# Attention phase tidy-up: the mask-build semaphore, the projection halves, and weight load and rounding statements

A Trainium2 kernel in raw Bass, reviewed for correctness before it was run.

## The reference

~~~python
import numpy as np
import jax
import jax.numpy as jnp
def _softmax(x, axis=-1):
    return jax.nn.softmax(x, axis=axis)
def _gelu(x):
    return jax.nn.gelu(x, approximate=True)
def _silu(x):
    return jax.nn.silu(x)
def _sigmoid(x):
    return jax.nn.sigmoid(x)
def _layernorm(x, axis=-1, eps=1e-05):
    m = jnp.mean(x, axis=axis, keepdims=True)
    v = jnp.var(x, axis=axis, keepdims=True)
    return (x - m) / jnp.sqrt(v + eps)
def _scatter_add(tgt, idx, src, axis=0):
    return tgt.at[idx].add(src)
def _segment_sum(src, seg, n):
    return jax.ops.segment_sum(src, seg, n)
kernel_name = 'mk_flamingo_gated_d1_seqx_r2_c5b1e1'
def setup_inputs(seed: int=0):
    np.random.seed(seed)
    _w = jnp.asarray
    def _rec_inputs():
        import jax
        import jax.numpy as jnp
        _rk = jax.random.key(seed)
        x = -0.0002928 + 1 * jax.random.normal(jax.random.fold_in(_rk, 1), (32, 256, 512), jnp.float32)
        _lenS = 256 - jax.random.randint(jax.random.fold_in(_rk, 7), (32,), 0, max(1, 256 // 4) + 1, jnp.int32)
        _lenS2 = 256 - jax.random.randint(jax.random.fold_in(_rk, 8), (32,), 0, max(1, 256 // 4) + 1, jnp.int32)
        _ctx_1024P = jax.random.normal(jax.random.fold_in(_rk, 11), (32, 16, 512), jnp.float32)
        _ctx_1024c = jax.random.dirichlet(jax.random.fold_in(_rk, 511), 0.3 * jnp.ones((16,), jnp.float32), (32, 256))
        _ctx_1024t = jnp.einsum('bsk,bkd->bsd', _ctx_1024c, _ctx_1024P)
        _ctx_1024t = _ctx_1024t * jax.lax.rsqrt(jnp.mean(jnp.square(_ctx_1024t)) + 1e-12) * 0.953939
        ctx_1024 = -1.39393e-06 + 0.999914 * (_ctx_1024t + 0.3 * jax.random.normal(jax.random.fold_in(_rk, 611), (32, 256, 512), jnp.float32))
        _validS = jnp.arange(256)[None, :] < _lenS[:, None]
        _validS2 = jnp.arange(256)[None, :] < _lenS2[:, None]
        _causal = jnp.tril(jnp.ones((256, 256), dtype=bool))
        mask_BxS2_if1 = jnp.where(jnp.ones((32, 256), dtype=bool), 1, 0).astype(jnp.int32)
        _g = jax.random.normal(jax.random.fold_in(_rk, 9001), (2, 1), jnp.float32)
        _g = jnp.sign(_g) * jnp.maximum(jnp.abs(_g), 1.0) + (_g == 0) * 1.0
        g_xattn = _g[0]
        g_ffn = _g[1]
        return (x, ctx_1024, mask_BxS2_if1, g_xattn, g_ffn)
    x, ctx_1024, mask_BxS2_if1, g_xattn, g_ffn = _rec_inputs()
    def _L0_xattn_setup():
        import jax, jax.numpy as jnp
        import numpy as np
        D_MODEL = 512
        N_HEADS = 16
        HEAD_DIM = D_MODEL // N_HEADS
        ROPE_BASE = 10000.0
        def apply_rope(x):
            b, s, h, d = x.shape
            h_half = d // 2
            theta = 1.0 / ROPE_BASE ** (jnp.arange(0, d, 2, dtype=jnp.float32) / d)
            idx_theta = jnp.arange(s, dtype=jnp.float32)[:, None] * theta[None, :]
            cos = jnp.cos(idx_theta)[None, :, None, :]
            sin = jnp.sin(idx_theta)[None, :, None, :]
            xs = x.reshape(b, s, h, h_half, 2)
            x0, x1 = (xs[..., 0], xs[..., 1])
            out = jnp.stack((x0 * cos - x1 * sin, x1 * cos + x0 * sin), axis=-1)
            return out.reshape(b, s, h, d)
        key = jax.random.key(seed)
        ks = jax.random.split(key, 8)
        B, S, D = (2, 1024, D_MODEL)
        scale = 0.02
        return {'Q': jax.random.normal(ks[0], (B, S, D), dtype=jnp.float32), 'K': jax.random.normal(ks[1], (B, S, D), dtype=jnp.float32), 'V': jax.random.normal(ks[2], (B, S, D), dtype=jnp.float32), 'attention_mask': jnp.ones((B, S), dtype=jnp.int32), 'Wq': jax.random.normal(ks[3], (D, D), dtype=jnp.float32) * scale, 'Wk': jax.random.normal(ks[4], (D, D), dtype=jnp.float32) * scale, 'Wv': jax.random.normal(ks[5], (D, D), dtype=jnp.float32) * scale, 'Wo': jax.random.normal(ks[6], (D, D), dtype=jnp.float32) * scale, 'bo': jax.random.normal(ks[7], (D,), dtype=jnp.float32) * scale}
    _L0_xattn_all = _L0_xattn_setup()
    _L0_xattn_in = {k: v for k, v in _L0_xattn_all.items() if k in ('Wq', 'Wk', 'Wv', 'Wo', 'bo')}
    del _L0_xattn_all
    def _L0_ffn_setup():
        import jax, jax.numpy as jnp
        import numpy as np
        DIM = 512
        HIDDEN = 1536
        SCALE = 1.0 / 127.0
        def _dequant(w_int, dtype):
            return w_int.astype(dtype) * jnp.asarray(SCALE, dtype)
        key = jax.random.key(seed)
        k_x, k_g, k_u, k_d = jax.random.split(key, 4)
        x = jax.random.normal(k_x, (4, 1024, DIM), dtype=jnp.float32)
        w_gate = jax.random.randint(k_g, (HIDDEN, DIM), -127, 128, dtype=jnp.int32)
        w_up = jax.random.randint(k_u, (HIDDEN, DIM), -127, 128, dtype=jnp.int32)
        w_down = jax.random.randint(k_d, (DIM, HIDDEN), -127, 128, dtype=jnp.int32)
        return {'x': x, 'w_gate': w_gate, 'w_up': w_up, 'w_down': w_down}
    _L0_ffn_all = _L0_ffn_setup()
    _L0_ffn_in = {k: v for k, v in _L0_ffn_all.items() if k in ('w_gate', 'w_up', 'w_down')}
    del _L0_ffn_all
    return {'x': x, 'ctx_1024': ctx_1024, 'mask_BxS2_if1': mask_BxS2_if1, 'g_xattn': g_xattn, 'g_ffn': g_ffn, 'L0_xattn_Wq': _L0_xattn_in['Wq'], 'L0_xattn_Wk': _L0_xattn_in['Wk'], 'L0_xattn_Wv': _L0_xattn_in['Wv'], 'L0_xattn_Wo': _L0_xattn_in['Wo'], 'L0_xattn_bo': _L0_xattn_in['bo'], 'L0_ffn_w_gate': _L0_ffn_in['w_gate'], 'L0_ffn_w_up': _L0_ffn_in['w_up'], 'L0_ffn_w_down': _L0_ffn_in['w_down']}
def reference(x, ctx_1024, mask_BxS2_if1, g_xattn, g_ffn, L0_xattn_Wq, L0_xattn_Wk, L0_xattn_Wv, L0_xattn_Wo, L0_xattn_bo, L0_ffn_w_gate, L0_ffn_w_up, L0_ffn_w_down):
    import jax
    import jax.numpy as jnp
    def _L0_xattn_ref(Q, K, V, attention_mask, Wq, Wk, Wv, Wo, bo):
        import jax, jax.numpy as jnp
        import numpy as np
        D_MODEL = 512
        N_HEADS = 16
        HEAD_DIM = D_MODEL // N_HEADS
        ROPE_BASE = 10000.0
        def apply_rope(x):
            b, s, h, d = x.shape
            h_half = d // 2
            theta = 1.0 / ROPE_BASE ** (jnp.arange(0, d, 2, dtype=jnp.float32) / d)
            idx_theta = jnp.arange(s, dtype=jnp.float32)[:, None] * theta[None, :]
            cos = jnp.cos(idx_theta)[None, :, None, :]
            sin = jnp.sin(idx_theta)[None, :, None, :]
            xs = x.reshape(b, s, h, h_half, 2)
            x0, x1 = (xs[..., 0], xs[..., 1])
            out = jnp.stack((x0 * cos - x1 * sin, x1 * cos + x0 * sin), axis=-1)
            return out.reshape(b, s, h, d)
        b, s, d = Q.shape
        q = (Q @ Wq.T).reshape(b, s, N_HEADS, HEAD_DIM)
        k = (K @ Wk.T).reshape(b, s, N_HEADS, HEAD_DIM)
        v = (V @ Wv.T).reshape(b, s, N_HEADS, HEAD_DIM)
        q = apply_rope(q)
        k = apply_rope(k)
        scores = jnp.einsum('bnhd,bmhd->bhnm', q, k) / jnp.sqrt(jnp.float32(HEAD_DIM))
        pad = (attention_mask != 0)[:, None, None, :]
        scores = jnp.where(pad, scores, -jnp.inf)
        causal = jnp.tril(jnp.ones((s, s), dtype=bool))[None, None]
        scores = jnp.where(causal, scores, -jnp.inf)
        attn = jax.nn.softmax(scores, axis=-1)
        out = jnp.einsum('bhnm,bmhd->bnhd', attn, v).reshape(b, s, d)
        return out @ Wo.T + bo
    def _L0_ffn_ref(x, w_gate, w_up, w_down):
        import jax, jax.numpy as jnp
        import numpy as np
        DIM = 512
        HIDDEN = 1536
        SCALE = 1.0 / 127.0
        def _dequant(w_int, dtype):
            return w_int.astype(dtype) * jnp.asarray(SCALE, dtype)
        wg = _dequant(w_gate, x.dtype)
        wu = _dequant(w_up, x.dtype)
        wd = _dequant(w_down, x.dtype)
        gate = jnp.einsum('bsd,hd->bsh', x, wg)
        up = jnp.einsum('bsd,hd->bsh', x, wu)
        h = jax.nn.silu(gate) * up
        return jnp.einsum('bsh,dh->bsd', h, wd)
    x = x + jnp.tanh(g_xattn[0]) * _L0_xattn_ref(_layernorm(x, axis=-1), ctx_1024, ctx_1024, mask_BxS2_if1, L0_xattn_Wq, L0_xattn_Wk, L0_xattn_Wv, L0_xattn_Wo, L0_xattn_bo)
    x = x + jnp.tanh(g_ffn[0]) * _L0_ffn_ref(_layernorm(x, axis=-1), L0_ffn_w_gate, L0_ffn_w_up, L0_ffn_w_down)
    return x
_drawn_inputs = setup_inputs
def setup_inputs(seed=0):
    import zlib
    import numpy as np
    out = dict(_drawn_inputs(seed))
    spreads = {}
    factors = {'L0_xattn_Wq': 7.552, 'L0_xattn_Wk': 7.536, 'L0_xattn_bo': 2.679}
    for name, (base, spread) in spreads.items():
        noise = np.random.default_rng([zlib.crc32(name.encode()), seed]).standard_normal(out[name].shape)
        drawn = base * np.exp(spread * noise) if base else spread * noise
        out[name] = jnp.asarray(drawn.astype(out[name].dtype))
    for name, factor in factors.items():
        out[name] = (out[name] * factor).astype(out[name].dtype)
    return out
~~~

## The kernel before

This version passed the check below.

Parts that the change does not touch are left out, as marked.

~~~python
import math
from contextlib import ExitStack
import numpy as np
import concourse.bass as bass
from concourse import mybir
F32 = mybir.dt.float32
F32R = mybir.dt.float32r
I32 = mybir.dt.int32
ALU = mybir.AluOpType
ACT = mybir.ActivationFunctionType
AX = mybir.AxisListType
P = 128
B, S, D = 32, 256, 512
H, DH = 16, 32
HID = 1536
TT = S // P
KT = D // P
HG = P // DH
HT = HID // P
EPS = 1e-5
SCALE = 1.0 / math.sqrt(DH)
DEQ = float(np.float32(1.0 / 127.0))
STACK = 3 * DH
STACK_DMAS = 3 * HG
ROPE_BASE = 10000.0
BIG = 1.0e30
# ... lines 27 to 55 left out
def attention_phase(nc, x, ctx_t, mask, g_xattn, wq_t, wk_t, wv_t, wo_t, bo, cos, sin, causal, ident, x2_dram):
    with ExitStack() as ctx:
        def sb(name, shape, dt=F32):
            return ctx.enter_context(nc.sbuf_tensor(name, shape, dt))
        def pb(name):
            return ctx.enter_context(nc.psum_tensor(name, [P, 512], F32))
        def sem(name):
            return ctx.enter_context(nc.semaphore(name))
        weights = {"k": wk_t, "q": wq_t, "v": wv_t, "o": wo_t}
        w_hi = {n: sb(f"w{n}_hi", [P, KT, D], F32R) for n in weights}
        w_lo = {n: sb(f"w{n}_lo", [P, KT, D], F32R) for n in weights}
        identity = sb("identity", [P, P])
        cos_sb = sb("cos_sb", [P, TT, DH])
        sin_sb = sb("sin_sb", [P, TT, DH])
        causal_sb = sb("causal_sb", [P, 3 * P])
        gate = sb("gate", [P, 1])
        gate_bo = sb("gate_bo", [P, D])
# ... lines 73 to 96 left out
        v_sb = sb("v_sb", [P, 2, TT, D])
        w_stage = [room[:, :, :, :].rearrange("p a b n -> p (a b) n") for room in (v_sb, res_room)]
        mask_int = sb("mask_int", [P, S], I32)
        pad = sb("pad", [P, S])
        mask_sb = sb("mask_sb", [P, 2, 3 * P])
        prob = sb("prob", [P, 4, 3 * P])
        neg_max = sb("neg_max", [P, 4, TT])
        row_sum = sb("row_sum", [P, 4, TT])
        row_rcp = sb("row_rcp", [P, 4, TT])
        probt = sb("probt", [P, 2, 3 * P])
        ot_hi = sb("ot_hi", [P, KT, S], F32R)
        ot_lo = sb("ot_lo", [P, KT, S], F32R)
        proj_ps = [pb(f"proj_ps{t}") for t in range(TT)]
        tr_ps = pb("tr_ps")
        score_ps = [pb(f"score_ps{n}") for n in range(2)]
        probt_ps = pb("probt_ps")
        out_ps = [pb(f"out_ps{n}") for n in range(2)]
        consts_loaded = sem("consts_loaded")
        weight_loaded = [sem(f"w{n}_loaded") for n in weights]
        weight_rounded = sem("weight_rounded")
        weight_split = sem("weight_split")
        gate_ready = sem("gate_ready")
        gate_bo_ready = sem("gate_bo_ready")
        half_ready = sem("half_ready")
        x_loaded = sem("x_loaded")
        ctx_loaded = sem("ctx_loaded")
        mask_loaded = sem("mask_loaded")
        ctx_rounded = sem("ctx_rounded")
        ctx_split = sem("ctx_split")
        res_loaded = sem("res_loaded")
        res_ready = sem("res_ready")
        stats_ready = sem("stats_ready")
        moments_ready = sem("moments_ready")
        var_ready = sem("var_ready")
        rstd_ready = sem("rstd_ready")
        shift_ready = sem("shift_ready")
        xn_ready = sem("xn_ready")
        pad_ready = sem("pad_ready")
        mask_ready = sem("mask_ready")
        projected = {n: sem(f"{n}_projected") for n in "qkvo"}
        transposed = {n: sem(f"{n}_transposed") for n in "xqk"}
        rounded = {n: sem(f"{n}_rounded") for n in "xqk"}
        split = {n: sem(f"{n}_split") for n in "xqk"}
        rope_read = {n: sem(f"{n}_rope_read") for n in "qk"}
        rope_added = {n: sem(f"{n}_rope_added") for n in "qk"}
        k_stacked = sem("k_stacked")
        q_stacked = [sem(f"q_stacked{u}") for u in range(2)]
        v_copied = sem("v_copied")
        scored = sem("scored")
        masked = sem("masked")
        exp_done = sem("exp_done")
        rcp_done = sem("rcp_done")
        normed = sem("normed")
        prob_transposed = sem("prob_transposed")
        probt_copied = sem("probt_copied")
        pv_done = sem("pv_done")
        out_rounded = sem("out_rounded")
        out_split = sem("out_split")
        out_half_read = sem("out_half_read")
        x2_ready = sem("x2_ready")
        x2_stored = sem("x2_stored")
        CONSTS = 6
        block = ctx.enter_context(nc.Block())
        @block.sync
        def _(sp):
            for dst, src in ((identity, ident), (cos_sb, cos), (sin_sb, sin), (causal_sb, causal)):
                sp.dma_start(dst[:], src).then_inc(consts_loaded, 16)
            sp.dma_start(gate[:, :], g_xattn.to_broadcast([P, 1])).then_inc(consts_loaded, 16)
            sp.dma_start(gate_bo[:, :], bo.to_broadcast([P, D])).then_inc(consts_loaded, 16)
            def load_weight(n):
                if n >= 2:
                    sp.wait_ge(weight_split, n - 1)
                sp.dma_start(w_stage[n % 2], list(weights.values())[n].rearrange("(k p) n -> p k n", p=P)).then_inc(weight_loaded[n], 16)
            def load_x(b):
                if b.exists:
                    tokens = x[b.row].rearrange("(t p) d -> p t d", p=P)
                    sp.wait_ge(xn_ready, b.count(TT, 0))
                    sp.dma_start(x_raw[:, :, :], tokens).then_inc(x_loaded, 16)
            def load_residual(b):
                if b.exists:
                    tokens = x[b.row].rearrange("(t p) d -> p t d", p=P)
                    sp.wait_ge(x2_stored, b.count(16, 0))
                    sp.dma_start(x_res[:, :, :], tokens).then_inc(res_loaded, 16)
            def load_ctx(b):
                if b.exists:
                    features = ctx_t[b.row].rearrange("(k p) s -> p k s", p=P)
                    sp.wait_ge(ctx_split, b.count(1, 0))
                    sp.dma_start(ctx_raw[:, :, :], features).then_inc(ctx_loaded, 16)
            def load_mask(b):
                if b.exists:
                    keys = mask[bass.ds(b.row, 1), :].to_broadcast([P, S])
                    sp.wait_ge(pad_ready, b.count(1, 0))
                    sp.dma_start(mask_int[:, :], keys).then_inc(mask_loaded, 16)
            def stack_k(b):
                if b.exists:
                    sp.wait_ge(split["k"], b.count(2, 2))
                    dst = k_stack[:, b.c, :, :].rearrange("r (t q) s -> r t q s", q=HG)
                    for block_no, src in enumerate((kt_hi, kt_lo, kt_hi)):
                        for q in range(HG):
                            sp.dma_start(dst[block_no * DH:(block_no + 1) * DH, :, q, :].bitcast(F32),
                                         src[q * DH:(q + 1) * DH, :, :].bitcast(F32)).then_inc(k_stacked, 16)
            def stack_q(b, u):
                if b.exists:
                    if u == 0:
                        sp.wait_ge(split["q"], b.count(2, 2))
# ... lines 202 to 223 left out
            body(Batch(-1, 0))
            for n in range(1, len(weights)):
                load_weight(n)
            body(Batch(-1, 1))
# ... lines 228 to 231 left out
        def _(pool):
# ... lines 233 to 240 left out
            def inverse_std(b):
                if b.exists:
# ... lines 243 to 245 left out
                    pool.wait_ge(rstd_ready, b.count(1, 1))
                    nc.gpsimd.tensor_tensor(shift[:, :], neg_mean[:, :], rstd[:, :], ALU.mult).then_inc(shift_ready, 1)
            def rope_add(name, b, t):
                if b.exists:
                    pool.wait_ge(rope_read[name], b.count(TT, t + 1))
                    nc.gpsimd.tensor_tensor(roped[name][:, t, :], roped[name][:, t, :], rope_sin[:, :],
                                            ALU.add).then_inc(rope_added[name], 1)
            def residual(b):
                if b.exists:
                    pool.wait_ge(gate_bo_ready, 2)
                    pool.wait_ge(res_loaded, b.count(16, 16))
                    nc.gpsimd.tensor_tensor(x_res[:, :, :], x_res[:, :, :], gate_bo[:, :].unsqueeze(1).to_broadcast([P, TT, D]),
                                            ALU.add).then_inc(res_ready, 1)
            def body(b):
                rope_add("k", b + 1, 1)
                for t in range(TT):
                    rope_add("q", b + 1, t)
                residual(b + -1)
                inverse_std(b + 2)
                split_ctx(b + 2)
                rope_add("k", b + 2, 0)
            for c in range(2):
                body(Batch(-1, c))
            each_batch(pool, body)
            body(Batch(B // 2, 0))
        @block.scalar
        def _(act):
            act.wait_ge(consts_loaded, 16 * CONSTS)
            nc.scalar.activation(gate[:, :], gate[:, :], ACT.Tanh).then_inc(gate_ready, 1)
            def round_weight(n):
                name = list(weights)[n]
                act.wait_ge(weight_loaded[n], 16)
                nc.scalar.activation(w_hi[name][:, :, :], w_stage[n % 2],
                                     ACT.Copy).then_inc(weight_rounded, 1)
            def exponentials(b, h):
                if not b.exists:
                    return
                n = h % 4
                act.wait_ge(masked, b.count(H, h + 1))
                for t, (lo, hi) in enumerate(((0, P), (P, 3 * P))):
                    last = nc.scalar.activation(prob[:, n, lo:hi], prob[:, n, lo:hi], ACT.Exp, bias=neg_max[:, n, t:t + 1],
                                                scale=-1.0, accum_out=row_sum[:, n, t:t + 1])
                last.then_inc(exp_done, 1)
            def copy_probt(b, h):
                if not b.exists:
                    return
                act.wait_ge(pv_done, b.count(H, h - 1))
                act.wait_ge(prob_transposed, b.count(H, h + 1))
                nc.scalar.activation(probt[:, h % 2, :], probt_ps[:, 0:3 * P], ACT.Copy).then_inc(probt_copied, 1)
            def round_transposed(name, b, u, dst):
                if b.exists:
                    if name == "x":
                        act.wait_ge(projected["q"], b.count(TT, 0))
                    elif name == "k":
                        act.wait_ge(k_stacked, b.count(16 * STACK_DMAS, 0))
                    else:
                        act.wait_ge(q_stacked[u], b.count(16 * STACK_DMAS, 0))
                    act.wait_ge(transposed[name], b.count(2, u + 1))
                    nc.scalar.activation(dst[:, 2 * u:2 * u + 2, :], tr_ps[:, :].rearrange("p (k s) -> p k s", k=2),
                                         ACT.Copy).then_inc(rounded[name], 1)
            def copy_v(b, t):
                if b.exists:
                    act.wait_ge(pv_done, b.count(H, -H))
                    act.wait_ge(projected["v"], b.count(TT, t + 1))
                    nc.scalar.activation(v_sb[:, b.c, t, :], proj_ps[t][:, :], ACT.Copy).then_inc(v_copied, 1)
            def round_out(b, g):
                if not b.exists:
# ... lines 313 to 317 left out
                act.wait_ge(pv_done, b.count(H, HG * g + HG))
                nc.scalar.activation(ot_hi[:, g, :], out_ps[g % 2][:, 0:S], ACT.Copy).then_inc(out_rounded, 1)
            def normalise(b, t):
                if b.exists:
# ... lines 322 to 353 left out
        def _(dve):
            dve.wait_ge(gate_ready, 1)
            nc.vector.tensor_scalar(gate_bo[:, :], gate_bo[:, :], gate[:, 0:1], None, ALU.mult).then_inc(gate_bo_ready, 2)
            def split_weight(n):
                name = list(weights)[n]
                dve.wait_ge(weight_rounded, n + 1)
                nc.vector.tensor_tensor(w_lo[name][:, :, :], w_stage[n % 2],
                                        w_hi[name][:, :, :].bitcast(F32), ALU.subtract).then_inc(weight_split, 1)
            def statistics(b):
                if b.exists:
# ... lines 364 to 370 left out
            def variance(b):
                if b.exists:
# ... lines 373 to 376 left out
                    dve.wait_ge(moments_ready, b.count(1, 1))
                    nc.vector.tensor_scalar(neg_mean[:, :], moments[:, :, 0], -1.0, None, ALU.mult)
                    nc.vector.tensor_scalar(var_eps[:, :], moments[:, :, 1], EPS, None, ALU.add).then_inc(var_ready, 1)
            def split_transposed(name, b, u, hi, lo):
                if b.exists:
                    dve.wait_ge(rounded[name], b.count(2, u + 1))
                    nc.vector.tensor_tensor(lo[:, 2 * u:2 * u + 2, :], tr_ps[:, :].rearrange("p (k s) -> p k s", k=2),
                                            hi[:, 2 * u:2 * u + 2, :].bitcast(F32), ALU.subtract).then_inc(split[name], 1)
            def rope_cos(name, b, t):
                if b.exists:
                    if t:
                        dve.wait_ge(rope_added[name], b.count(TT, t))
                    elif name == "q":
                        dve.wait_ge(rope_added["k"], b.count(TT, TT))
                    else:
                        dve.wait_ge(rope_added["q"], b.count(TT, 0))
                    dve.wait_ge(transposed[name], b.count(2, 0))
                    dve.wait_ge(projected[name], b.count(TT, t + 1))
                    table = cos_sb[:, t, :].unsqueeze(1).to_broadcast([P, H, DH])
                    nc.vector.tensor_tensor(roped[name][:, t, :].rearrange("p (h d) -> p h d", h=H),
                                            proj_ps[t][:, :].rearrange("p (h d) -> p h d", h=H), table, ALU.mult)
                    sine_product(t, 0)
            def rope_sin_odd(name, b, t):
                if b.exists:
                    sine_product(t, 1).then_inc(rope_read[name], 1)
            def sine_product(t, e):
                pairs = proj_ps[t][:, :].rearrange("p (h i e) -> p h i e", h=H, e=2)
                signs = sin_sb[:, t, :].rearrange("p (i e) -> p i e", e=2)[:, :, e].unsqueeze(1).to_broadcast([P, H, DH // 2])
                return nc.vector.tensor_tensor(rope_sin[:, :].rearrange("p (h i e) -> p h i e", h=H, e=2)[:, :, :, e],
                                               pairs[:, :, :, 1 - e], signs, ALU.mult)
            def round_ctx(b):
                if b.exists:
                    dve.wait_ge(projected["v"], b.count(TT, 0))
                    dve.wait_ge(ctx_loaded, b.count(16, 16))
                    nc.vector.tensor_copy(ctx_hi[:, :, :], ctx_raw[:, :, :]).then_inc(ctx_rounded, 1)
            def padding(b):
                if b.exists:
                    dve.wait_ge(mask_loaded, b.count(16, 16))
                    nc.vector.tensor_scalar(pad[:, :], mask_int[:, :], 0.0, -BIG, ALU.is_equal, ALU.mult).then_inc(pad_ready, 1)
            def build_mask(b):
                if b.exists:
                    dve.wait_ge(pad_ready, b.count(1, 1))
                    for lo, hi in ((0, P), (P, 3 * P)):
                        last = nc.vector.scalar_tensor_tensor(mask_sb[:, b.c, lo:hi], pad[:, 0:hi - lo], 1.0,
                                                              causal_sb[:, lo:hi], ALU.mult, ALU.add)
                    last.then_inc(mask_ready, 1)
            def scores_there(b, h):
                if not b.exists:
                    return
                dve.wait_ge(prob_transposed, b.count(H, h - 3))
                dve.wait_ge(scored, b.count(H, h + 1))
            def mask_scores(b, h):
                if not b.exists:
                    return
                n = h % 4
                for t, (lo, hi) in enumerate(((0, P), (P, 3 * P))):
                    last = nc.vector.tensor_tensor_reduce(out=prob[:, n, lo:hi], in0=score_ps[h % 2][:, lo:hi],
                                                          in1=mask_sb[:, b.c, lo:hi], scale=-SCALE, scalar=3.0e38, op0=ALU.add,
                                                          op1=ALU.min, accum_out=neg_max[:, n, t:t + 1])
                last.then_inc(masked, 1)
            def reciprocal_sum(b, h):
                if not b.exists:
                    return
                dve.wait_ge(exp_done, b.count(H, h + 1))
                nc.vector.reciprocal(row_rcp[:, h % 4, :], row_sum[:, h % 4, :]).then_inc(rcp_done, 1)
            def normalise_probs(b, h):
                if not b.exists:
                    return
                n = h % 4
                dve.wait_ge(rcp_done, b.count(H, h + 1))
                for t, (lo, hi) in enumerate(((0, P), (P, 3 * P))):
                    last = nc.vector.tensor_scalar(prob[:, n, lo:hi], prob[:, n, lo:hi], row_rcp[:, n, t:t + 1], None, ALU.mult)
                last.then_inc(normed, 1)
            def split_out(b, g):
                if not b.exists:
                    return
                dve.wait_ge(out_rounded, b.count(KT, g + 1))
                nc.vector.tensor_tensor(ot_lo[:, g, :], out_ps[g % 2][:, 0:S], ot_hi[:, g, :].bitcast(F32),
                                        ALU.subtract).then_inc(out_split, 1)
            def add_residual(b, t):
# ... lines 457 to 459 left out
                dve.wait_ge(projected["o"], b.count(TT, t + 1))
                nc.vector.scalar_tensor_tensor(x_res[:, t, :], proj_ps[t][:, :], gate[:, 0:1], x_res[:, t, :],
                                               ALU.mult, ALU.add).then_inc(x2_ready, 1)
            weight_at = {(-2, 11): 0, (-2, 14): 1, (-1, 4): 2}
            def body(b):
# ... lines 465 to 482 left out
                        rope_sin_odd("q", b + 1, s // 2 - 1)
                    if s in (2, 6):
                        split_out(b + -1, 2 + s // 4)
                    if s in (4, 6):
                        split_transposed("k", b + 1, (s - 4) // 2, kt_hi, kt_lo)
                    if s == 7:
                        statistics(b + 2)
                    if s in (8, 10):
                        split_transposed("q", b + 1, (s - 8) // 2, qt_hi, qt_lo)
                    if s == 9:
                        round_ctx(b + 2)
                        padding(b + 1)
                    if s in (10, 12):
                        add_residual(b + -1, (s - 10) // 2)
                    if s == 11:
                        build_mask(b + 1)
                    if s in (12, 14):
                        split_out(b, (s - 12) // 2)
                    if s in (13, 15):
                        split_transposed("x", b + 2, (s - 13) // 2, xnt_hi, xnt_lo)
                    if s == 14:
                        rope_cos("k", b + 2, 0)
                    if s == 15:
                        rope_sin_odd("k", b + 2, 0)
            dve.wait_ge(consts_loaded, 16 * CONSTS)
            body(Batch(-1, 0))
            body(Batch(-1, 1))
            split_weight(3)
            each_batch(dve, body)
            body(Batch(B // 2, 0))
        @block.tensor
        def _(pe):
            def passes(out, hi, lo, w, halves):
                steps = [(st, mv, k) for k in range(KT)
                         for st, mv in ((hi, w_hi[w]), (hi, w_lo[w]), (lo, w_hi[w]))]
                n = len(steps)
                at = {"first": range(n // 2), "second": range(n // 2, n), "all": range(n)}[halves]
                for i in at:
                    st, mv, k = steps[i]
                    last = nc.tensor.matmul(out[:, :], st(k), mv[:, k, :], start=(i == 0), stop=(i == n - 1))
                return last
            def project(name, b, t, halves="all"):
                if not b.exists:
                    return
                if halves != "second":
                    if name == "k":
                        pe.wait_ge(weight_split, 1)
                        pe.wait_ge(ctx_split, b.count(1, 1))
                        pe.wait_ge(x2_ready, (b + -3).count(TT, t + 1))
                    elif name == "q":
                        pe.wait_ge(weight_split, 2)
                        pe.wait_ge(split["x"], b.count(2, 2))
                        pe.wait_ge(rope_read["k"], b.count(TT, t + 1))
                    elif name == "v":
                        pe.wait_ge(weight_split, 3)
                        pe.wait_ge(rope_read["q"], b.count(TT, t + 1))
                    else:
                        pe.wait_ge(weight_split, 4)
                        pe.wait_ge(out_split, b.count(KT, KT))
                        if (b + 2).exists:
                            pe.wait_ge(v_copied, (b + 2).count(TT, t + 1))
                        else:
                            pe.wait_ge(x2_ready, (b + -1).count(TT, t + 1))
                src = {"q": (xnt_hi, xnt_lo), "k": (ctx_hi, ctx_lo), "v": (ctx_hi, ctx_lo), "o": (ot_hi, ot_lo)}[name]
                hi, lo = ((lambda k, a=a: a[:, k, t * P:(t + 1) * P]) for a in src)
                last = passes(proj_ps[t], hi, lo, name, halves)
                if halves != "first":
                    last.then_inc(projected[name], 1)
                elif name == "o" and t == TT - 1:
                    last.then_inc(out_half_read, 1)
            def transpose(name, b, u):
                if not b.exists:
                    return
                if name == "x":
                    pe.wait_ge(split["x"] if u else split["q"], b.count(2, u) if u else b.count(2, 0))
                    pe.wait_ge(xn_ready, b.count(TT, TT))
                    src = xn
                else:
                    before = {"k": "x", "q": "k"}[name]
                    pe.wait_ge(split[name] if u else split[before], b.count(2, 1) if u else b.count(2, 2))
                    pe.wait_ge(rope_added[name], b.count(TT, TT))
                    src = roped[name]
                for k in range(2):
                    for t in range(TT):
                        at = (k * TT + t) * P
                        last = nc.tensor.transpose(tr_ps[:, at:at + P], src[:, t, (2 * u + k) * P:(2 * u + k + 1) * P],
                                                   identity[:, :])
                last.then_inc(transposed[name], 1)
            def score(b, h):
                if not b.exists:
                    return
                if h == 0:
                    pe.wait_ge(k_stacked, b.count(16 * STACK_DMAS, 16 * STACK_DMAS))
                if h % (H // 2) == 0:
                    pe.wait_ge(q_stacked[h // (H // 2)], b.count(16 * STACK_DMAS, 16 * STACK_DMAS))
                pe.wait_ge(masked, b.count(H, h - 1))
                bank = score_ps[h % 2]
                nc.tensor.matmul(bank[:, P:3 * P], q_stack[:, h, P:2 * P], k_stack[:, b.c, h, :], start=True, stop=True)
                nc.tensor.matmul(bank[:, 0:P], q_stack[:, h, 0:P], k_stack[:, b.c, h, 0:P],
# ... lines 582 to 590 left out
            def product(b, h):
# ... lines 592 to 598 left out
                bank = out_ps[g % 2]
                rows = slice(q * DH, (q + 1) * DH)
                nc.tensor.matmul(bank[rows, 0:S], v_sb[:, b.c, 0, h * DH:(h + 1) * DH], probt[:, h % 2, 0:S], start=True, stop=False)
                nc.tensor.matmul(bank[rows, P:S], v_sb[:, b.c, 1, h * DH:(h + 1) * DH], probt[:, h % 2, S:3 * P],
                                 start=False, stop=True).then_inc(pv_done, 1)
            def body(b):
                for s in range(H):
# ... lines 606 to 614 left out
                    name, row = (("q", b + 1), ("v", b + 1), ("o", b + -1), ("k", b + 2))[s // 4]
                    project(name, row, s % 4 // 2, ("first", "second")[s % 2])
            pe.wait_ge(consts_loaded, 16 * CONSTS)
            for c in range(2):
# ... lines 619 to 621 left out
def ffn_phase(nc, x2_dram, g_ffn, w_ffn, ident, out_dram):
    with ExitStack() as ctx:
        def sb(name, shape, dt=F32):
            return ctx.enter_context(nc.sbuf_tensor(name, shape, dt))
        def pb(name):
            return ctx.enter_context(nc.psum_tensor(name, [P, 512], F32))
        def sem(name):
            return ctx.enter_context(nc.semaphore(name))
        WG, WU, WD = 0, 1, 2
        w_hi = sb("ffn_hi", [P, HT, 3, D], F32R)
        w_lo = sb("ffn_lo", [P, HT, 3, D], F32R)
        w_stage = sb("w_stage", [P, 3, 3, D])
        x2 = sb("x2", [P, 2, TT, D])
        xn = sb("ffn_xn", [P, TT, D])
# ... lines 636 to 689 left out
        def _(sp):
            sp.dma_start(identity[:, :], ident).then_inc(consts_loaded, 16)
            sp.dma_start(gate[:, :], g_ffn.to_broadcast([P, 1])).then_inc(consts_loaded, 16)
            def load_weights(k):
                if k >= 3:
                    sp.wait_ge(w_checked, k - 2)
                sp.dma_start(w_stage[:, k % 3, :, :].bitcast(I32), w_ffn[:, k, :, :]).then_inc(w_loaded[k % 3], 16)
            def load(b):
                if b.exists:
# ... lines 699 to 728 left out
        def _(act):
            act.wait_ge(consts_loaded, 32)
            nc.scalar.activation(gate[:, :], gate[:, :], ACT.Tanh).then_inc(gate_ready, 1)
            def round_x(b, u):
                if b.exists:
                    act.wait_ge(x_transposed, b.count(2, u + 1))
                    nc.scalar.activation(xt_hi[:, b.c, 2 * u:2 * u + 2, :], tr_ps[:, :].rearrange("p (k s) -> p k s", k=2),
                                         ACT.Copy).then_inc(x_rounded, 1)
            def tanh(b, k):
                act.wait_ge(silu_done, b.count(HT, k - 1))
                act.wait_ge(gu_done, b.count(HT, k + 1))
                nc.scalar.activation(th[:, k % 2, :], gu_ps[k % 3][:, 0:S], ACT.Tanh, scale=0.5 * DEQ).then_inc(tanh_done, 1)
            def round_hidden(b, k):
                act.wait_ge(down_step, b.count(HT, k - 2))
                act.wait_ge(hid_done, b.count(HT, k + 1))
                nc.scalar.activation(hid_hi[:, k % 3, :], hid[:, k % 2, :], ACT.Copy).then_inc(hid_rounded, 1)
            def round_weights(k):
                act.wait_ge(w_float, k + 1)
                nc.scalar.activation(w_hi[:, k, :, :], w_stage[:, k % 3, :, :], ACT.Copy).then_inc(w_rounded, 1)
            def check_weights(k):
                act.wait_ge(w_split, k + 1)
                nc.scalar.activation(w_stage[:, k % 3, :, :], w_lo[:, k, :, :].bitcast(F32), ACT.Square,
                                     accum_out=lo_squares[:, k:k + 1]).then_inc(w_checked, 1)
            for u in range(2):
# ... lines 753 to 771 left out
        def _(dve):
            dve.wait_ge(gate_ready, 1)
            nc.vector.tensor_scalar(gate[:, :], gate[:, :], DEQ, None, ALU.mult).then_inc(gate_scaled, 1)
            nc.vector.memset(ones[:, :], 1.0).then_inc(ones_ready, 1)
            def float_weights(k):
                dve.wait_ge(w_loaded[k % 3], 16 * (k // 3 + 1))
                nc.vector.tensor_copy(w_stage[:, k % 3, :, :], w_stage[:, k % 3, :, :].bitcast(I32)).then_inc(w_float, 1)
            def split_weights(k):
                dve.wait_ge(w_rounded, k + 1)
                nc.vector.tensor_tensor(w_lo[:, k, :, :], w_stage[:, k % 3, :, :], w_hi[:, k, :, :].bitcast(F32),
                                        ALU.subtract).then_inc(w_split, 1)
            def statistics(b):
# ... lines 784 to 796 left out
            def variance(b):
                if b.exists:
                    dve.wait_ge(moments_ready, b.count(1, 1))
                    nc.vector.tensor_scalar(var_eps[:, :], moments[:, :, 1], EPS, None, ALU.add).then_inc(var_ready, 1)
            def normalise(b, t):
                if b.exists:
                    dve.wait_ge(x_transposed, b.count(2, 0))
                    dve.wait_ge(rstd_ready, b.count(1, 1))
                    nc.vector.tensor_scalar(xn[:, t, :], x2[:, b.c, t, :], moments[:, t, 0:1], rstd[:, t:t + 1],
                                            ALU.subtract, ALU.mult).then_inc(xn_ready, 1)
            def split_x(b, u):
                if b.exists:
# ... lines 809 to 811 left out
            def silu(b, k):
                dve.wait_ge(tanh_done, b.count(HT, k + 1))
                nc.vector.scalar_tensor_tensor(silu2[:, k % 2, :], th[:, k % 2, :], 1.0, gu_ps[k % 3][:, 0:S],
                                               ALU.add, ALU.mult).then_inc(silu_done, 1)
            def hidden(b, k):
                dve.wait_ge(hid_rounded, b.count(HT, k - 1))
                dve.wait_ge(silu_done, b.count(HT, k + 1))
                nc.vector.scalar_tensor_tensor(hid[:, k % 2, :], silu2[:, k % 2, :], 0.5 * DEQ * DEQ, gu_ps[k % 3][:, S:2 * S],
                                               ALU.mult, ALU.mult).then_inc(hid_done, 1)
            def split_hidden(b, k):
                dve.wait_ge(down_step, b.count(HT, k - 2))
# ... lines 823 to 825 left out
            def output(b, t):
                dve.wait_ge(down_step, b.count(HT, HT))
                nc.vector.scalar_tensor_tensor(x2[:, b.c, t, :], down_ps[b.c][t][:, :], gate[:, 0:1], x2[:, b.c, t, :],
                                               ALU.mult, ALU.add).then_inc(y_ready, 1)
            first = Batch(0, 0)
            statistics(first)
            statistics_there(first)
            aggregate(first)
            variance(first)
            for t in range(TT):
                normalise(first, t)
            float_weights(0)
            split_x(first, 0)
            split_weights(0)
            split_x(first, 1)
            float_weights(1)
            split_weights(1)
# ... lines 843 to 881 left out
        def _(pe):
            def gate_up(b, k, with_lo):
# ... lines 884 to 888 left out
                for w in (WG, WU):
                    steps = [(w_hi, xt_hi, i) for i in range(KT)] + [(w_hi, xt_lo, i) for i in range(KT)]
                    if with_lo:
                        steps += [(w_lo, xt_hi, i) for i in range(KT)]
                    for n, (weights, xt, i) in enumerate(steps):
                        last = nc.tensor.matmul(gu_ps[k % 3][:, w * S:(w + 1) * S], weights[:, k, w, i * P:(i + 1) * P],
                                                xt[:, b.c, i, :], start=(n == 0), stop=(n == len(steps) - 1))
                last.then_inc(gu_done, 1)
            def down(b, k, with_lo):
# ... lines 898 to 900 left out
                for t in range(TT):
                    steps = [(hid_hi, w_hi), (hid_lo, w_hi)] + ([(hid_hi, w_lo)] if with_lo else [])
                    for n, (hid_part, weights) in enumerate(steps):
                        last = nc.tensor.matmul(down_ps[b.c][t][:, :], hid_part[:, k % 3, t * P:(t + 1) * P], weights[:, k, WD, :],
                                                start=(k == 0 and n == 0), stop=(k == HT - 1 and n == len(steps) - 1))
                last.then_inc(down_step, 1)
            def transpose(b, u):
                if b.exists:
                    pe.wait_ge(xn_ready, b.count(TT, TT))
                    pe.wait_ge(x_split, b.count(2, u))
                    for k in range(2):
                        for t in range(TT):
                            at = (k * TT + t) * P
                            last = nc.tensor.transpose(tr_ps[:, at:at + P], xn[:, t, (2 * u + k) * P:(2 * u + k + 1) * P],
                                                       identity[:, :])
                    last.then_inc(x_transposed, 1)
# ... lines 917 to 926 left out
            for u in range(2):
                transpose(Batch(0, 0), u)
            first = Batch(0, 0)
            row(first, True)
            pe.wait_ge(ones_ready, 1)
            pe.wait_ge(lo_summed, 1)
# ... lines 933 to 953 left out
def kernel(x, ctx_1024, mask_BxS2_if1, g_xattn, g_ffn, L0_xattn_Wq, L0_xattn_Wk, L0_xattn_Wv, L0_xattn_Wo, L0_xattn_bo,
# ... lines 955 to 972 left out
    d = {n: nc.dram_tensor(f"in_{n}", a.shape, mybir.dt.from_np(a.dtype), kind="ExternalInput").ap() for n, a in arrays.items()}
    x2_dram = nc.dram_tensor("x2_scratch", (B, S, D), F32, kind="Internal").ap()
    out = nc.dram_tensor("out_y", (B, S, D), F32, kind="ExternalOutput").ap()
# ... lines 976 to 981 left out
~~~

## The change

The edit simplifies the hand-synchronised attention phase without changing its schedule. It drops the semaphore that announced a finished attention mask, because the mask is both built and consumed on VectorE and later waits already order the two. It narrows the projection helpers to the two halves that the TensorE schedule issues. It also rewrites the weight load and the weight rounding as shorter statements.

~~~diff
--- before.py
+++ after.py
@@ -131,9 +131,8 @@
         rstd_ready = sem("rstd_ready")
         shift_ready = sem("shift_ready")
         xn_ready = sem("xn_ready")
         pad_ready = sem("pad_ready")
-        mask_ready = sem("mask_ready")
         projected = {n: sem(f"{n}_projected") for n in "qkvo"}
         transposed = {n: sem(f"{n}_transposed") for n in "xqk"}
         rounded = {n: sem(f"{n}_rounded") for n in "xqk"}
         split = {n: sem(f"{n}_split") for n in "xqk"}
@@ -165,9 +164,10 @@
             sp.dma_start(gate_bo[:, :], bo.to_broadcast([P, D])).then_inc(consts_loaded, 16)
             def load_weight(n):
                 if n >= 2:
                     sp.wait_ge(weight_split, n - 1)
-                sp.dma_start(w_stage[n % 2], list(weights.values())[n].rearrange("(k p) n -> p k n", p=P)).then_inc(weight_loaded[n], 16)
+                rows = list(weights.values())[n].rearrange("(k p) n -> p k n", p=P)
+                sp.dma_start(w_stage[n % 2], rows).then_inc(weight_loaded[n], 16)
             def load_x(b):
                 if b.exists:
                     tokens = x[b.row].rearrange("(t p) d -> p t d", p=P)
                     sp.wait_ge(xn_ready, b.count(TT, 0))
@@ -274,10 +274,9 @@
             nc.scalar.activation(gate[:, :], gate[:, :], ACT.Tanh).then_inc(gate_ready, 1)
             def round_weight(n):
                 name = list(weights)[n]
                 act.wait_ge(weight_loaded[n], 16)
-                nc.scalar.activation(w_hi[name][:, :, :], w_stage[n % 2],
-                                     ACT.Copy).then_inc(weight_rounded, 1)
+                nc.scalar.activation(w_hi[name][:, :, :], w_stage[n % 2], ACT.Copy).then_inc(weight_rounded, 1)
             def exponentials(b, h):
                 if not b.exists:
                     return
                 n = h % 4
@@ -416,11 +415,10 @@
             def build_mask(b):
                 if b.exists:
                     dve.wait_ge(pad_ready, b.count(1, 1))
                     for lo, hi in ((0, P), (P, 3 * P)):
-                        last = nc.vector.scalar_tensor_tensor(mask_sb[:, b.c, lo:hi], pad[:, 0:hi - lo], 1.0,
-                                                              causal_sb[:, lo:hi], ALU.mult, ALU.add)
-                    last.then_inc(mask_ready, 1)
+                        nc.vector.scalar_tensor_tensor(mask_sb[:, b.c, lo:hi], pad[:, 0:hi - lo], 1.0,
+                                                       causal_sb[:, lo:hi], ALU.mult, ALU.add)
             def scores_there(b, h):
                 if not b.exists:
                     return
                 dve.wait_ge(prob_transposed, b.count(H, h - 3))
@@ -511,21 +509,21 @@
             each_batch(dve, body)
             body(Batch(B // 2, 0))
         @block.tensor
         def _(pe):
-            def passes(out, hi, lo, w, halves):
+            def passes(out, hi, lo, w, half):
                 steps = [(st, mv, k) for k in range(KT)
                          for st, mv in ((hi, w_hi[w]), (hi, w_lo[w]), (lo, w_hi[w]))]
                 n = len(steps)
-                at = {"first": range(n // 2), "second": range(n // 2, n), "all": range(n)}[halves]
+                at = {"first": range(n // 2), "second": range(n // 2, n)}[half]
                 for i in at:
                     st, mv, k = steps[i]
                     last = nc.tensor.matmul(out[:, :], st(k), mv[:, k, :], start=(i == 0), stop=(i == n - 1))
                 return last
-            def project(name, b, t, halves="all"):
-                if not b.exists:
-                    return
-                if halves != "second":
+            def project(name, b, t, half):
+                if not b.exists:
+                    return
+                if half == "first":
                     if name == "k":
                         pe.wait_ge(weight_split, 1)
                         pe.wait_ge(ctx_split, b.count(1, 1))
                         pe.wait_ge(x2_ready, (b + -3).count(TT, t + 1))
@@ -544,10 +542,10 @@
                         else:
                             pe.wait_ge(x2_ready, (b + -1).count(TT, t + 1))
                 src = {"q": (xnt_hi, xnt_lo), "k": (ctx_hi, ctx_lo), "v": (ctx_hi, ctx_lo), "o": (ot_hi, ot_lo)}[name]
                 hi, lo = ((lambda k, a=a: a[:, k, t * P:(t + 1) * P]) for a in src)
-                last = passes(proj_ps[t], hi, lo, name, halves)
-                if halves != "first":
+                last = passes(proj_ps[t], hi, lo, name, half)
+                if half == "second":
                     last.then_inc(projected[name], 1)
                 elif name == "o" and t == TT - 1:
                     last.then_inc(out_half_read, 1)
             def transpose(name, b, u):
~~~

## The check

The check is the build for the chip, then a run in the instruction-level simulator with its race detector on. The run must end, and the outputs must be finite and agree with the reference within bounds. The ways it can end:

A. it passes
B. a data race: two accesses to the same memory (SBUF, PSUM or DRAM) that nothing orders, a PSUM bank conflict among them
C. a semaphore race: a wait that different increments can meet, or an increment or clear that is not ordered with a wait and can change what the wait sees
D. deadlock or hang: instructions wait on each other for ever, whether the build finds the cycle, the simulator stops, or the run times out
E. NaN or inf turns up in an output or on the way
F. wrong values: finite, but they differ from the reference by more than the check allows
G. a read of memory that was never written or still holds another tile's data, or an access out of bounds
H. the build refuses the kernel: no space, an operand or instruction that the hardware rules do not allow, or a check of the builder such as low-precision accumulation
I. the chip stops the program with an error

## The review, before the run

**Mask semaphore (the riskiest part).** `build_mask` writes `mask_sb[:, b.c, ...]` on VectorE, and `mask_scores` reads it on VectorE. The code does not treat program order as enough for a VectorE read after write: `build_mask` itself waits on `pad_ready`, which VectorE increments. Another ordering is therefore needed.

No shown line waits on `mask_ready`. `scores_there` waits only on `prob_transposed` and `scored`, and `mask_scores` has no wait. An increment without a waiter orders nothing, so the old version already depended on a transitive chain.

Steady state:
- `build_mask(b + 1)` runs at s == 11 of row b, and row b's later `mask_scores` increment `masked`.
- ScalarE waits on `masked` before `exponentials` and increments `exp_done`; VectorE waits on that in `reciprocal_sum`.
- TensorE's `score(b + 1, 0)` waits on `masked` at `b.count(H, -1)`, which is head 14 of row b.
- VectorE then waits on `scored` before the first read of the new mask.

First row, where that `masked` target is 0 and orders nothing:
- In the body for row -1, `split_transposed("x", b + 2, 0)` runs at s == 13, after `build_mask(0)`, and increments `split["x"]`.
- TensorE's x transpose with u = 1 waits for that increment, and ScalarE then increments `rounded["x"]`.
- VectorE waits on `rounded["x"]` at s == 15, before any `mask_scores(0, ...)`.

Last rows: for b = 30, row 32 does not exist and the x chain vanishes, but the `masked`/`exp_done` chain runs.

These chains rest on a later VectorE increment covering earlier VectorE writes. The passing kernel relies on that already: `neg_mean` is written without an increment, `var_ready` is attached to the next instruction, and GpSimd reads `neg_mean` after `rstd_ready`. Likewise the `roped` cosine product is covered only by `rope_read`.

**Mask reuse.** `mask_sb` has two slots by `b.c`. `build_mask(b + 1)` overwrites the slot of row b - 1, whose reads precede it on VectorE and are unchanged. `pad` was never guarded by `mask_ready`; `padding` and its `pad_ready` count are untouched.

**Projection halves.** With KT = 4, `steps` has 12 entries: "first" is 0–5 and "second" is 6–11. `start` still fires at i == 0 and `stop` at i == 11, so each accumulation group is the same. For these two values, `half == "first"` equals the old `!= "second"`, and `half == "second"` equals the old `!= "first"`. `projected[name]` still rises TT = 2 per row, and `out_half_read` still rises once, after the first half of the second "o" tile.

**Callers.** The visible call passes `("first", "second")[s % 2]`. For each name, s % 4 gives (t0, first), (t0, second), (t1, first), (t1, second), so each group opens and closes once. The three lines left out after `for c in range(2):` have room for just the prologue body, the loop and the final body. A call relying on the removed default would fail at build; none is shown.

**Weight load and rounding.** `rows` is the same rearranged access pattern, local to `load_weight`, and is used at once. The stage index `n % 2`, the wait `weight_split >= n - 1` and the increment of 16 are unchanged. `round_weight` is only joined onto one line.

**Other effects.** One semaphore fewer cannot exhaust the pool. No shape, dtype, PSUM bank or arithmetic changes, so numerics, finiteness and initialisation carry over.

The place that deserves the least trust is the elided VectorE body. A leftover wait on `mask_ready` there would be an undefined name and stop the build. The natural places for such a wait, `scores_there` and `mask_scores`, are both shown and have none.

Chances: A 93%, B 2.5%, C 0.5%, D 0.5%, E 0.3%, F 0.5%, G 0.4%, H 2%, I 0.3%.

Forecast: A

## The result

The version passed the check.

## Which parts matter

Each of these was run through the same check:

- the change without its part at lines 135 to 135 (from `mask_ready = sem("mask_ready")`) of the kernel before: passed the check
- the change without its part at lines 169 to 169 (from `sp.dma_start(w_stage[n % 2], list(weights.values())[n].rearrange("(k p`) of the kernel before: passed the check

## Why

The change passes because nothing in it alters what an engine waits for. The deleted increment had no waiter, and the rest is the same instruction stream written differently.

**The mask semaphore.** The kernel before incremented `mask_ready` in `build_mask`, and the change removes both the declaration and the increment. A leftover wait in any traced line, printed or left out, would have used an undefined name and stopped the build. The version passed, so no traced line names it; the semaphore ordered nothing before either.

The run that kept only the declaration at line 135 also passed. It lacked the increment too, so it shows that an unused semaphore does no harm.

**What orders the mask.** `build_mask` writes `mask_sb` and `mask_scores` reads it, both on VectorE. From row 1 on, the likely chain is this:
- TensorE's `pe.wait_ge(masked, b.count(H, h - 1))` at h = 0 needs head 14 of the row before.
- That head's increment follows the mask build at s == 11, provided its `mask_scores` is traced after that step. The calling lines are left out.
- VectorE then waits on `scored` in `scores_there`.

For row 0 the `masked` target is 0, so that chain orders nothing. The x transposes of row 1 appear to cover it, provided row 0's first `mask_scores` is traced after them (the calling lines are left out):
- In the body of row -1, `split_transposed("x", b + 2, ...)` with u = 0 is traced at s == 13, after `build_mask(b + 1)` at s == 11, and increments `split["x"]`.
- TensorE's u = 1 transpose waits for that increment, and ScalarE then rounds the result.
- VectorE waits on `rounded["x"]` for u = 1 at s == 15.

Both chains need an increment on a later VectorE instruction to cover earlier VectorE writes. The kernel uses the same rule in full view in `rope_cos`. The cosine product writes `roped` with no increment, `rope_sin_odd` increments `rope_read` later, and GpSimd waits on `rope_read` before it reads `roped`.

A small slip here would be to move `build_mask` after the x splits. Row 0's mask would then lose that cover, and another order would have to be found for it (not run).

**The projection halves.** With KT = 4 there are 12 steps, 0–5 and 6–11. For the two remaining values, `half == "first"` equals the old `halves != "second"`, and `half == "second"` equals the old `halves != "first"`. `start` still falls on step 0 and `stop` on step 11.

A call that relied on the removed default, or passed "all" for a row that exists, would have raised an error at build. The pass shows that none was traced. Testing `half == "first"` at the end would have incremented `projected` after six of the twelve matmuls, letting readers in early (not run).

**Weight load and rounding.** `rows` names the same access pattern that was written inline. The run without that part passed as well, so the two forms are interchangeable here. `round_weight` is one statement on one line instead of two.

**What is not settled.** No run moves the mask build or removes a wait, so which chain the race detector relies on is a reading of the code. Whether it would accept the mask read on VectorE program order alone is also untested.

## On a chip

The pass does not show that the mask writes have landed on silicon before VectorE reads them. The Trainium skill's "VectorE: DVE Perf Modes" measured stale same-engine reads where no semaphore lay between two consecutive instructions; here, by the code, waits on other engines appear to lie between. No chip run is shown.

## The review in hindsight

The forecast was right. The deciding step was the observation that "An increment without a waiter orders nothing", joined with the remark that `scores_there` and `mask_scores` hold no wait on `mask_ready`. The pass rules out what the review trusted least, a leftover wait in the elided VectorE body.

The review also looked past the steady state to row 0, where the `masked` target is 0, and found a separate chain there.

One step is stated more firmly than the print allows: "row b's later `mask_scores` increment `masked`" takes the trace position of head 14 as known, while the calls stand in lines left out. The words "before any `mask_scores(0, ...)`" do the same for row 0. This did not affect the forecast, because the removed increment had no waiter in either version.

## What to carry to other kernels

When a change deletes a semaphore, look for its waiters first: an increment that nothing waits on orders nothing, and a wait left behind in a traced line stops the build as an undefined name. Then find what really orders the write and the read, and redo it for the first row, where a target such as `b.count(H, -1)` can be 0 and pass at once. When a helper loses a mode, compare its conditions for each value that remains; where the removed mode now raises an error, a clean build shows that no traced call reached it.
